# A change to a kernel

A Trainium2 kernel in raw Bass. Each change is traced through the code before it is run; then its result is given, and at the end why.

## The inputs

From the reference program:

~~~python
kernel_name = 'mk_conv_attn_hybrid_d4_conv_nchw256_r4_0a10c4'
~~~

The reference program's inputs, by name, type and shape:

~~~text
x: float32 [8, 64, 16, 16]
L0_conv_w_off: float32 [27, 64, 3, 3]
L0_conv_b_off: float32 [27]
L0_conv_w_dcn: float32 [64, 64, 3, 3]
L0_conv_b_dcn: float32 [64]
L1_conv_phi_w: float32 [24, 256]
L1_conv_phi_b: float32 [24]
L1_conv_rms_w: float32 [256]
L1_conv_alpha_pre: float32 [1]
L1_conv_alpha_post: float32 [1]
L1_conv_alpha_res: float32 [1]
L1_conv_conv_w: float32 [64, 64, 3, 3]
L1_conv_conv_b: float32 [64]
L2_attn_w_qkv: float32 [64, 1536]
L2_attn_w_proj: float32 [512, 64]
L2_attn_b_proj: float32 [64]
L2_ffn_Wg: float32 [64, 8]
L2_ffn_bg: float32 [8]
L2_ffn_W1: float32 [8, 64, 256]
L2_ffn_b1: float32 [8, 256]
L2_ffn_W2: float32 [8, 256, 64]
L2_ffn_b2: float32 [8, 64]
L3_attn_Wp: float32 [32, 64]
L3_attn_bp: float32 [32]
L3_attn_Wg: float32 [1, 32]
L3_ffn_gate_w: float32 [64, 16]
L3_ffn_gate_b: float32 [16]
L3_ffn_w1: float32 [16, 64, 128]
L3_ffn_w2: float32 [16, 64, 128]
L3_ffn_w3: float32 [16, 128, 64]
~~~

## The kernel

This version passes the check below. Parts that the changes do not touch are left out, as marked.

~~~python
from contextlib import ExitStack
import numpy as np
import concourse.bass as bass
from concourse import mybir
ALU = mybir.AluOpType
ACT = mybir.ActivationFunctionType
AX = mybir.AxisListType
F32 = mybir.dt.float32
F32R = mybir.dt.float32r
B, C, HH, WW = 8, 64, 16, 16
S = HH * WW
P = 128
# ... lines 13 to 25 left out
E2, HID2 = 8, 256
E3, HID3 = 16, 128
A3 = 32
WINDOW = 16
NEG = -1e30
EPS5 = 1e-5
def layout(*fields):
    at, where = 0, {}
    for name, width in fields:
        where[name] = slice(at, at + width)
        at += width
    return where, at
CONST, NCONST = layout(("ident", P), ("pair_mean", P), ("half_mean", P), ("base", PT * 2 * TAPS), ("grid", WW),
                       ("causal", 2 * P), ("band", P), ("band_prev", P), ("sel_half", P), ("sel_image", J),
                       ("desc", E3), ("neg_half", 4), ("euler", 4), ("part_sum", 2 * NOFF), ("halves", C))
W64, NW64 = layout(("w_dcn", TAPS * C), ("conv_b", 1), ("b_dcn", 1), ("phi", STREAMS * NPHI), ("rms", STREAMS),
                   ("wg2", E2), ("wp", A3), ("wg3", E3))
WCV, NWCV = layout(("w_off", TAPS * NOFF), ("w_conv", TAPS * C))
WAT, NWAT = layout(("q", HPAIRS * 2 * C), ("k", HPAIRS * C), ("v", HPAIRS * 2 * C), ("p", HPAIRS * C))
W128, NW128 = layout(("b1", 2 * E2), ("w2_2", 2 * E2 * C), ("w3", E3 * C), ("b2", E2 // 2))
ROWS, NROWS = layout(("b_off", NOFF), ("b_proj", C), ("bg2", E2), ("bp", A3), ("wg", A3), ("bg3", E3),
                     ("phi_b", NPHI), ("alpha", 3))
CHUNK = 4
CW = CHUNK * P
NEXP = E2 * HID2
PIECE = 256
def shape_constants():
    c = np.zeros((P, NCONST), np.float32)
    p = np.arange(P)
    c[:, CONST["ident"]] = np.eye(P)
    c[:, CONST["pair_mean"]] = (p[:, None] // 2 == p[None] // 2) * 0.5
    c[:, CONST["half_mean"]] = (p[:, None] // C == p[None] // C) / C
    base = np.zeros((P, PT, TAPS, 2), np.float32)
    for pt in range(PT):
        s = pt * P + p
        for k in range(TAPS):
            base[:, pt, k, 0] = s // WW - 1 + k // 3
            base[:, pt, k, 1] = s % WW - 1 + k % 3
    c[:, CONST["base"]] = base.reshape(P, -1)
    c[:, CONST["grid"]] = np.arange(WW)
    c[:, CONST["causal"]] = np.concatenate([np.zeros((P, P)), np.where(p[None] <= p[:, None], 0.0, NEG)], 1)
    c[:, CONST["band"]] = (p[:, None] <= p[None]) & (p[:, None] > p[None] - WINDOW)
    c[:, CONST["band_prev"]] = p[:, None] - P > p[None] - WINDOW
    c[:B, CONST["sel_half"]] = np.arange(B)[:, None] // J == p[None] // C
    c[:B, CONST["sel_image"]] = np.arange(B)[:, None] % J == np.arange(J)[None]
    c[:, CONST["desc"]] = E3 - np.arange(E3)
    c[:, CONST["neg_half"]] = -0.5
    c[:, CONST["euler"]] = np.e
    c[:, CONST["part_sum"]] = (p[:, None] % (2 * NOFF) == np.arange(2 * NOFF)) & (p[:, None] < 4 * NOFF)
    c[:, CONST["halves"]] = p[:, None] % C == np.arange(C)[None]
    return c
# ... lines 77 to 90 stand in the diff
def attention_fills(s):
    a, i = divmod(s, HEADS)
    out = []
    if s == GATES_AT:
        out.append(("gS", 0))
    if s == DIAG_AT:
        out.append(("cB", 0))
    if s == 0:
        out.append(("q", 0, 1))
    if a + 1 < IMAGES and i in projections_at(a):
        out.append(projections(a + 1)[projections_at(a).index(i)])
    i -= 2 * (a == 0)
    if s in YA_AT:
        out.append(("yA", YA_AT.index(s) + 1))
    if s in XT_AT:
        out.append(("xT", XT_AT.index(s) + 2))
    if i == 6 and a >= 3 and a % 2 == 1:
        out.append(("yB", (a - 3) // 2))
    if i == 7 and a >= 3 and a % 2 == 1:
        out.append(("gB", (a - 3) // 2))
    if i == 1 and a in (4, 6):
        out.append(("zB", (a - 4) // 2))
    return out
FIRST_FILLS = {0: (("zB", 2),), 1: (("tB", 0),), 2: (("tB", 1),), 4: (("tB", 2),), 5: (("yB", 3),), 6: (("gB", 3),), 7: (("zB", 3),),
               10: (("fC", 0),), 13: (("yC", 0),), 15: (("tB", 3),), 16: (("pC", 0),), 18: (("wC", 0),), 19: (("fC", 1),),
               21: (("yD", 0),), 22: (("gD", 0),), 23: (("yC", 1),), 24: (("pC", 1),), 25: (("zD", 0),), 26: (("fC", 2),),
               28: (("wC", 1),), 29: (("tD", 0),), 31: (("yD", 1),)}
SECOND_FILLS = {0: (("gD", 1),), 2: (("yC", 2), ("pC", 2),), 3: (("zD", 1), ("fC", 3),), 5: (("wC", 2),), 6: (("tD", 1),),
                8: (("yD", 2), ("gD", 2),), 9: (("zD", 2),), 11: (("yC", 3),), 12: (("pC", 3),), 13: (("fE", 0), ("tD", 2),),
                15: (("oT", 0), ("wC", 3),), 19: (("yD", 3),), 21: (("gD", 3),), 22: (("zD", 3), ("fE", 1), ("oT", 1),), 23: (("tD", 3),),
                26: (("fE", 2),), 29: (("oT", 2),)}
PAIRS2, PAIRS3 = E2 // 2, E3 // 2
UNITS2, UNITS3 = 4 * PAIRS2, 4 * PAIRS3
HID_BANKS = (0, 1, 2, 6)
OUT_BANKS = (3, 4)
SILU_BANKS = (0, 2)
V_BANKS = (1, 6, 5)
WIDE = 4
STORE_AT = 7
FIRST_PROJECTIONS = [("q", 0, 0), ("v", 0, 0)]
FILLS = [("xT", 0), ("yA", 0)] + FIRST_PROJECTIONS + [("xT", 1)]
for _s in range(STEPS):
    FILLS += attention_fills(_s)
for _fills in (FIRST_FILLS, SECOND_FILLS):
    for _n in sorted(_fills):
        FILLS += _fills[_n]
FILLS += [("fE", 3), ("oT", 3)]
TRIPLE = 3
ST_TAPS = 6
X1_AT = (5, 8)
# ... lines 141 to 150 left out
FILL = {name: n for n, name in enumerate(FILLS)}
def hybrid_kernel(nc, x, w64, wcv, wat, w128, wexp, rows, consts, out):
    with ExitStack() as ctx:
# ... lines 154 to 168 left out
        X = sb("X", J, S)
# ... lines 170 to 177 left out
        lnst = sb("lnst", 3, NT)
# ... lines 179 to 205 left out
        with ExitStack() as early:
# ... lines 207 to 222 left out
            prods = [tensor(early, f"prod{n}", PT * 2, TRIPLE, S)[:] for n in range(3)]
        prods.append(Y2[:].rearrange("p t c -> p (t c)").rearrange("p (b k q) -> p b k q", b=2 * PT, k=TRIPLE))
# ... lines 225 to 276 left out
        dve_step = sem("dve_step")
# ... lines 278 to 308 left out
        st_copied = sem("st_copied")
# ... lines 310 to 353 left out
        lnvar_ready = sem("lnvar_ready")
        lninv_ready = sem("lninv_ready")
# ... lines 356 to 387 left out
        T_BANKS = (1, 2, 3, 4, 0, 7)
# ... lines 389 to 438 left out
        def _(pool):
# ... lines 440 to 582 left out
            def top_power():
                tops[0] += 1
                pool.wait_ge(top_diff_ready, tops[0])
                nc.gpsimd.tensor_tensor(tg[:, 5, 0:CHUNK], c_("euler"), tg[:, 4, 0:CHUNK], ALU.pow).then_inc(top_exp_ready, 1)
            zs = [0]
            def z_power():
                zs[0] += 1
                pool.wait_ge(z_ready, zs[0])
                nc.gpsimd.tensor_tensor(tg[:, 6, 16:16 + CHUNK], c_("euler"), tg[:, 6, 0:CHUNK], ALU.pow).then_inc(ez_ready, 1)
            def fold(buf, width, tiles):
                settle()
                while width > C:
                    width //= 2
                    step(nc.gpsimd.tensor_tensor(buf[:, :, 0:width], buf[:, :, 0:width], buf[:, :, width:2 * width], ALU.add))
                    settle()
                tt = T[:, tiles, :]
                nc.gpsimd.tensor_tensor(tt, tt, buf[:, :, 0:C], ALU.add).then_inc(fold_done, 1)
                pool.wait_ge(fold_done, folds[0] + 1)
                folds[0] += 1
            folds = [0]
            sums = [0]
            def add_unit(u):
                c, p = divmod(u, PAIRS2) if u < UNITS2 else divmod(u - UNITS2, PAIRS3)
                if p == 0:
                    return
                pool.wait_ge(combined, u + 1)
                if sums[0]:
                    pool.wait_ge(acc_added, sums[0])
                nc.gpsimd.tensor_tensor(acc[:, c % 2], acc[:, c % 2], weighted[:, u % 2], ALU.add).then_inc(acc_added, 1)
                sums[0] += 1
            def split_stage(m):
                pool.wait_ge(stage_loaded, 32 * (m + 1))
                for at in range(0, NEXP, PIECE):
                    step(nc.gpsimd.tensor_copy(WH[:, m, at:at + PIECE], stage[:, at:at + PIECE]))
                settle()
                for at in range(0, NEXP, PIECE):
                    nc.gpsimd.tensor_tensor(WL[:, m, at:at + PIECE], stage[:, at:at + PIECE], WH[:, m, at:at + PIECE].bitcast(F32),
                                            ALU.subtract).then_inc(stage_split, 1)
            pool.wait_ge(rows_loaded, 16)
            def add_proj_bias(c, n):
                pool.wait_ge(centered_ready, n)
                tt = T[:, 4 * c:4 * c + 4, :]
                step(nc.gpsimd.tensor_tensor(tt, tt, rw[:, ROWS["b_proj"]].unsqueeze(1).to_broadcast([P, CHUNK, C]), ALU.add))
            for s in range(STEPS + 2):
                a, i = divmod(s, HEADS)
                if 0 <= s < len(POOL_HALVES) - 1:
                    half_steps(POOL_HALVES[s], POOL_HALVES[s + 1])
                if s == 0:
                    batch_gates(1)
                if s == len(POOL_HALVES) - 1:
# ... lines 633 to 640 stand in the diff
                for n in ((0, 1) if s == 21 else (a - 1,) if i == 1 and a > 2 else ()):
                    pool.wait_ge(heads_normed, 2 * n + 2)
                    settle()
                    fold(pr8[:, 2 * (n % 2):2 * (n % 2) + 2], HEADS * C, slice(2 * n, 2 * n + 2))
                if s in SPLIT_AT:
                    split_stage(SPLIT_AT.index(s))
                if s in (38, 54):
                    top_power()
                if i == 7 and a in (2, 4, 6):
                    ln_power((a - 2) // 2)
            top_power()
            ln_scale(3)
            for u in range(UNITS2):
                add_unit(u)
                if u == 3:
                    top_power()
                    ln_scale(0)
                if u == 6:
                    z_power()
                if u == 7:
                    ln_scale(0)
                if u == 9:
                    ln_scale(1)
                if u == 10:
                    top_power()
                if u == 12:
                    z_power()
                if u == 13:
                    ln_scale(1)
                    ln_scale(2)
            for r in range(UNITS3):
                if r >= 1:
                    add_unit(UNITS2 + r - 1)
                if r == 2:
                    top_power()
                    z_power()
                if r == 6:
                    ln_scale(2)
                if r == 8:
                    ln_scale(3)
                if r == 10:
                    top_power()
                if r == 11:
                    z_power()
                if r == 15:
                    ln_scale(3)
                if r == 19:
                    top_power()
        @block.scalar
        def _(act):
# ... lines 691 to 767 left out
            for i in range(TAP_STEPS):
                if i >= ST_TAPS:
                    act.wait_ge(tap_done, i - ST_TAPS + 1)
                for h in range(2):
                    m = 2 * i + h
                    act.wait_ge(st_ready, m + 1)
                    nc.scalar.activation(ST[:, i % ST_TAPS, h].rearrange("p t s -> p (t s)"), PS[:, T_BANKS[m % 6], :],
                                         ACT.Copy).then_inc(st_copied, 1)
# ... lines 776 to 806 left out
            for s in range(STEPS + 1):
# ... lines 808 to 823 left out
                if s < STEPS:
                    if s == GATES_AT:
                        batch_bias(1)
                    for name in attention_fills(s):
# ... lines 828 to 859 left out
            for n in range(4 * UNITS2):
# ... lines 861 to 889 left out
                if n == 43:
                    y_evac("yD", 0)
# ... lines 892 to 901 left out
                if n == 63:
                    y_high(1, True)
                    y_evac("yD", 1)
            for n in range(4 * E3):
# ... lines 906 to 917 left out
                if n == 17:
                    copy_rows("tD", 1)
                    y_high(2, True)
                    y_evac("yD", 2)
# ... lines 922 to 935 left out
                if n == 39:
                    y_evac("yD", 3)
# ... lines 938 to 947 left out
        def _(dve):
# ... lines 949 to 1113 left out
            for j in range(J):
# ... lines 1115 to 1122 left out
                for t in range(TAPS // TRIPLE):
                    unit = 3 * j + t
                    if unit >= len(prods):
                        dve.wait_ge(st_ready, 2 * TRIPLE * (unit - len(prods) + 1))
                    for b in range(2 * PT):
                        hk = hats[:, 4 * j + b].rearrange("p (k c) q -> p c k q", c=2)[:, :, TRIPLE * t:TRIPLE * (t + 1)]
                        nc.vector.tensor_tensor(prods[unit % len(prods)][:, b].rearrange("p k (a b) -> p k a b", a=HH),
                                                hk[:, 0].unsqueeze(3).to_broadcast([P, TRIPLE, HH, WW]),
                                                hk[:, 1].unsqueeze(2).to_broadcast([P, TRIPLE, HH, WW]), ALU.mult).then_inc(prod_ready, 1)
# ... lines 1132 to 1184 left out
            def ln_center(c):
                ts = slice(4 * c, 4 * c + 4)
                settle()
                step(nc.vector.tensor_reduce(lnst[:, 0, ts], T[:, ts], AX.X, ALU.add))
                settle()
                nc.vector.scalar_tensor_tensor(Y[:, ts], lnst[:, 0, ts].unsqueeze(2).to_broadcast([P, CHUNK, C]), -1.0 / C, T[:, ts],
                                               ALU.mult, ALU.add).then_inc(centered_ready, 1)
            def ln_variance(c):
                ts = slice(4 * c, 4 * c + 4)
                norms[0] += 1
                dve.wait_ge(centered_ready, norms[0])
                step(nc.vector.tensor_tensor(Y2[:, ts, 0:C], Y[:, ts], Y[:, ts], ALU.mult))
                settle()
                step(nc.vector.tensor_reduce(lnst[:, 1, ts], Y2[:, ts, 0:C], AX.X, ALU.add))
                settle()
                nc.vector.tensor_scalar(lnst[:, 1, ts], lnst[:, 1, ts], 1.0 / C, EPS5, ALU.mult, ALU.add).then_inc(lnvar_ready, 1)
            def ln_stats(c):
                ln_center(c)
                ln_variance(c)
# ... lines 1204 to 1212 left out
            def ln_both(c):
                ts = ln_ready(c)
                nc.vector.tensor_tensor(Y2[:, ts, 0:2 * C].rearrange("p t (r c) -> p t r c", r=2), Y[:, ts].unsqueeze(2).to_broadcast([P, CHUNK, 2, C]),
                                        lnst[:, 2, ts].unsqueeze(2).unsqueeze(3).to_broadcast([P, CHUNK, 2, C]), ALU.mult).then_inc(y2_ready, 1)
# ... lines 1217 to 1235 left out
            ln_center(0)
            ln_variance(0)
            copy_square(1)
            ln_both(0)
# ... lines 1240 to 1288 left out
                ex = tg[:, 5, 0:CHUNK]
                tops[0] += 1
                dve.wait_ge(top_exp_ready, tops[0])
                step(nc.vector.tensor_scalar(w1, ex, 1.0, None, ALU.add))
                settle()
                step(nc.vector.reciprocal(w1, w1))
                settle()
                step(nc.vector.tensor_tensor(mk, ex, w1, ALU.mult))
                settle()
                step(nc.vector.tensor_tensor(h1, h1, wide(w1, E), ALU.mult))
                step(nc.vector.tensor_tensor(l2, l2, wide(mk, E), ALU.mult))
                settle()
                nc.vector.tensor_tensor(gate[:, 0 if E == E2 else 1, 4 * c:4 * c + 4, 0:E], h1, l2, ALU.add).then_inc(gate_ready, 1)
                dve.wait_ge(gate_ready, tops[0])
            def take_fills(s):
                for what in attention_fills(s):
                    if what[0] in ("yA", "yB", "zB"):
                        ln_evac(*what)
                    elif what[0] == "xT":
                        take_tokens(what[1])
                    elif what[0] == "cB":
                        dve.wait_ge(misc_filled, FILL["cB", 0] + 1)
                        nc.vector.tensor_copy(CB[:, BATCHES[1], 0], PS[:, 7, 0:2]).then_inc(misc_free, 1)
                        dve.wait_ge(misc_free, FILL["cB", 0] + 1)
                    elif what[0] == "gB":
                        take_logits(*what, rw[:, ROWS["bg2"]], E2)
            for s in range(STEPS):
                a, g = divmod(s, HEADS)
                dve.wait_ge(scores_ready, s + 1)
                if s >= 3:
                    dve.wait_ge(probs_ready, s - 2)
                nc.vector.tensor_tensor_reduce(MS[:, s % 3, 0:P], PS[:, s % 2, 0:P], c_("causal")[:, P:2 * P], -SCALE, 1e30,
                                               ALU.add, ALU.min, nmx[:, s % 3, 0:1])
                nc.vector.tensor_tensor_reduce(MS[:, s % 3, P:3 * P], PS[:, s % 2, P:3 * P], c_("causal"), -SCALE, 1e30,
                                               ALU.add, ALU.min, nmx[:, s % 3, 1:2]).then_inc(masked_ready, 1)
                if s in MID_INVERSE:
                    inverse()
                if s >= 1:
                    take_fills(s - 1)
                if s == 0:
                    take_tokens(1)
                    copy_logits(1)
                if s == 2:
                    gate_inverse(1)
                if s == GATES_AT + 1:
                    add_conv(2)
                    add_conv(3)
                if s == DIAG_AT + 1:
                    second_residual(2)
                    second_residual(3)
                if g == 3 and a >= 1:
# ... lines 1340 to 1351 stand in the diff
                        ln_center(a // 2 - 1)
                    if g == 1:
                        ln_variance(a // 2 - 1)
                    if g == 5:
                        ln_out(a // 2 - 1)
                if s in END_INVERSE:
                    inverse()
                if s in (37, 53):
                    top_first("gB", s // 16 - 2, E2)
                if s in (38, 54):
                    top_second(E2)
                if s in (42, 58):
                    top_gate(s // 16 - 2, E2)
            def combine(u):
                if u < UNITS2:
                    c, p = divmod(u, PAIRS2)
                    dve.wait_ge(out2_done, 2 * (u + 1))
                else:
                    c, p = divmod(u - UNITS2, PAIRS3)
                    dve.wait_ge(out3_done, u - UNITS2 + 1)
                dve.wait_ge(gate_spread[u % WIDE], 32 * (u // WIDE + 1))
                if u >= 2:
                    dve.wait_ge(acc_added, added(u - 1))
                to = weighted[:, u % 2] if p else acc[:, c % 2]
                if u < UNITS2:
                    nc.vector.scalar_tensor_tensor(to, PS[:, OUT_BANKS[u % 2], :], wk[:, W128["b2"]][:, p:p + 1], gate_wide[:, u % WIDE],
                                                   ALU.add, ALU.mult).then_inc(combined, 1)
                else:
                    nc.vector.tensor_tensor(to, PS[:, OUT_BANKS[u % 2], :], gate_wide[:, u % WIDE], ALU.mult).then_inc(combined, 1)
            def take_sum(name, c):
                dve.wait_ge(misc_filled, FILL[name, c] + 1)
                tt = T[:, 4 * c:4 * c + 4, :]
                nc.vector.tensor_tensor(tt, tt, PS[:, 7, 0:CHUNK * C].rearrange("p (t c) -> p t c", c=C), ALU.add).then_inc(misc_free, 1)
                dve.wait_ge(misc_free, FILL[name, c] + 1)
            take_fills(STEPS - 1)
            normalise(IMAGES - 1, 1)
            top_first("gB", 2, E2)
            top_second(E2)
            top_gate(2, E2)
            dve.wait_ge(fold_done, IMAGES)
            ln_stats(3)
            def window_bias(c):
                dve.wait_ge(misc_filled, FILL["pC", c] + 1)
                bank = PS[:, 7, 0:2 * CHUNK * A3].rearrange("p (t r a) -> p r t a", r=2, a=A3)
                step(nc.vector.tensor_tensor(PJ[:], bank[:, 0], rw[:, ROWS["bp"]].unsqueeze(1).to_broadcast([P, CHUNK, A3]), ALU.add))
                settle()
                nc.vector.tensor_tensor(PJ[:], bank[:, 1], PJ[:], ALU.add).then_inc(misc_free, 1)
            def window_logits(c):
                dve.wait_ge(tanh_done, c + 1)
                step(nc.vector.tensor_tensor(PJ[:], PJ[:], rw[:, ROWS["wg"]].unsqueeze(1).to_broadcast([P, CHUNK, A3]), ALU.mult))
                settle()
# ... lines 1403 to 1422 left out
            for u in range(UNITS2):
# ... lines 1424 to 1432 left out
                if u == 4:
                    take_sum("fC", 0)
                    ln_center(0)
                    ln_variance(0)
# ... lines 1437 to 1443 left out
                if u == 8:
                    window_add(0)
                    ln_center(0)
                    ln_variance(0)
                    take_sum("fC", 1)
                    ln_center(1)
                if u == 9:
                    ln_variance(1)
# ... lines 1452 to 1464 left out
                if u == 13:
                    window_add(1)
                    ln_center(1)
                    ln_variance(1)
                    ln_center(2)
                    ln_variance(2)
                if u == 14:
                    ln_low(1)
            for r in range(UNITS3):
                for i in range(2):
# ... lines 1475 to 1486 left out
                    if r == 8 and i == 0:
                        ln_center(3)
                    if r == 9 and i == 0:
                        ln_variance(3)
# ... lines 1491 to 1502 left out
                    if r == 5 and i == 1:
                        top_gate(1, E3)
                        window_add(2)
                        ln_center(2)
# ... lines 1507 to 1512 left out
                    if r == 16 and i == 1:
                        ln_center(3)
# ... lines 1515 to 1528 left out
                if r == 6:
                    ln_variance(2)
# ... lines 1531 to 1538 left out
                if r == 16:
                    ln_variance(3)
# ... lines 1541 to 1547 left out
        def _(pe):
            mm = nc.tensor.matmul
            def keep_awake(bank, times, width):
                for _ in range(times):
                    mm(PS[:, bank, 0:width], ident, cst[:, 0:width], start=True, stop=True)
# ... lines 1553 to 1555 left out
            keep_awake(1, 2, 2 * P)
# ... lines 1557 to 1574 left out
            for ip in range(NP):
                j, pt = divmod(ip, PT)
                for h in range(2):
# ... lines 1578 to 1582 left out
                        pe.wait_ge(u_copied_dve, U_DVE.index(m) + 1)
                    hs = slice(h * C, (h + 1) * C)
                    px = slice(pt * P, (pt + 1) * P)
                    for r, (gg, ww) in enumerate(((GH, DH), (GH, DL), (GL, DH))):
                        for a in range(2):
                            ins = mm(PS[:, 1 + 2 * (n % 3) + a, 0:288], gg[hs, j, px], ww[hs, a * 288:(a + 1) * 288],
                                     start=(r == 0), stop=(r == 2))
                    ins.then_inc(u_ready, 1)
            def interpolate(v):
                j, k = divmod(v, TAPS)
                pe.wait_ge(st_copied, 2 * v + 2)
                if k == 0 and j >= 2:
                    pe.wait_ge(x1_tile_ready, j - 1)
                if k == 0 and j == 3:
                    pe.wait_ge(logits_ready, 1)
                for qt in range(PT):
                    for h in range(2):
                        ins = mm(PS[h * C:(h + 1) * C, 5 + j % 2, 0:S], U[:, 4 * j + 2 * qt + h, k * C:(k + 1) * C],
                                 ST[:, v % ST_TAPS, h, qt], start=(k + qt == 0), stop=(k + qt == TAPS))
                ins.then_inc(tap_done, 1)
            pe.wait_ge(u_copied, len(U_ACT))
            pe.wait_ge(u_copied_dve, len(U_DVE))
            def group_means(b):
                pe.wait_ge(x1_moments_ready, b + 1)
                at = (256, 0)[b]
                mm(PS[:, SMALL_BANK[b], at:at + 4], c_("pair_mean"), mv[:, 1, BATCHES[b]].rearrange("p j m -> p (j m)"), start=True,
                   stop=True).then_inc(x1_group_ready, 1)
            def square_means(b):
                pe.wait_ge(sq_ready, b + 1)
                at = (264, 8)[b]
                mm(PS[:, SMALL_BANK[b], at:at + 2], c_("half_mean"), small[:, 20 + 2 * b:22 + 2 * b], start=True, stop=True).then_inc(q_ready, 1)
            def coefficients(b):
                pe.wait_ge(pb_ready, 2 * b + 2)
                at = (272, 16)[b]
                mm(PS[0:B, LOGIT_BANK[b], at:at + NPHI], PB[:], weff[:], start=True, stop=True).then_inc(coef_ready, 1)
            spread = cst[0:B, CONST["sel_half"]]
            def conv(r, lo, hi):
                pe.wait_ge(g2_ready, 2 * r + 2)
                if r == 1 and lo == 0:
                    pe.wait_ge(conv_added, 2)
                for k in range(lo, hi):
                    ky, kx = divmod(k, 3)
                    ins = mm(PS[:, 5, :], w_conv[:, k, :], G2[r][:, :, ky:ky + HH, kx:kx + WW], start=(k == 0), stop=(k == TAPS - 1))
                if hi == TAPS:
                    ins.then_inc(conv_ready, 1)
            for i in range(TAP_STEPS):
                j, k = divmod(i, TAPS)
                if i == PE_GROUP:
                    group_means(0)
                if i == PE_SQUARE:
# ... lines 1633 to 1638 stand in the diff
                    m = 2 * i + h
                    if m >= 6:
                        pe.wait_ge(st_copied, m - 5)
                    for qt in range(PT):
                        for pt in range(PT):
                            ins = nc.tensor.transpose(PS[:, T_BANKS[m % 6], (2 * qt + pt) * P:(2 * qt + pt + 1) * P],
                                                      prods[i // TRIPLE % len(prods)][:, 2 * pt + h, k % TRIPLE, qt * P:(qt + 1) * P], ident)
                    ins.then_inc(st_ready, 1)
                if i % TRIPLE == TRIPLE - 1 and i >= TRIPLE:
                    for v in range(i - 2 * TRIPLE + 1, i - TRIPLE + 1):
                        interpolate(v)
                if i in CONV_AT:
                    if i == CONV_AT[0]:
                        pe.wait_ge(conv_block_loaded, 32)
                        pe.wait_ge(x1_tile_ready, 3)
                    n = CONV_AT.index(i)
                    conv(0, n * TAPS // len(CONV_AT), (n + 1) * TAPS // len(CONV_AT))
            for v in range(TAP_STEPS - TRIPLE, TAP_STEPS):
                interpolate(v)
            pe.wait_ge(st_copied, 2 * TAP_STEPS)
            pe.wait_ge(wat_loaded, 16)
            pe.wait_ge(v3_ready, 1)
            mm(PS[:, 7, 32:36].rearrange("p (j k) -> p j k", k=2), spread, V3[0:B, 0, BATCHES[0], 1:3], start=True, stop=True).then_inc(cb_ready, 1)
            for part, bank, (stationary, moving) in ((0, 1, ("q", "k")), (1, 3, ("v", "p"))):
                for g in range(HEADS):
                    odd, hp = divmod(g, HPAIRS)
                    hs = slice(odd * C, (odd + 1) * C)
                    ins = mm(PS[:, bank + odd, hp * C:(hp + 1) * C], wa[hs, WAT[stationary]][:, hp * P:(hp + 1) * P],
                             wa[hs, WAT[moving]][:, hp * C:(hp + 1) * C], start=True, stop=True)
# ... lines 1668 to 1673 stand in the diff
            def take(*name):
                assert FILLS[fills[0]] == name, (FILLS[fills[0]], name)
                if fills[0]:
                    pe.wait_ge(misc_free, fills[0])
                else:
                    pe.wait_ge(cb_copied, 2)
                fills[0] += 1
            def transpose_x(j):
                pe.wait_ge(x2_ready, j + 1)
                take("xT", j)
                for pt in range(PT):
                    ins = nc.tensor.transpose(PS[:, 7, pt * P:(pt + 1) * P], X1[:, j, pt * P:(pt + 1) * P], ident)
                ins.then_inc(misc_filled, 1)
            yts = [0]
# ... lines 1688 to 1695 stand in the diff
            def project(name):
                kind, a, i = name
                take(*name)
                for r in range(2):
                    rs = slice(r * C, (r + 1) * C)
                    if kind == "q":
                        g = 4 * i + 2 * r
                        ins = mm(PS[:, 6 + r, 0:S], AV[rs, g * C:(g + 2) * C], YA[rs, a * S:(a + 1) * S], start=True, stop=True)
                    else:
                        ins = mm(PS[:, 6 + r, :], YA[rs, (2 * a + r) * P:(2 * a + r + 1) * P], AV[rs, 512:1024], start=True, stop=True)
                ins.then_inc(misc_filled, 1)
            def small_projection(name, c, weight, width):
                take(name, c)
                at, n = SW[weight][0], 2 * width
                for q in range(CHUNK):
                    t = 4 * c + q
                    ins = mm(PS[:, 7, q * n:(q + 1) * n], YTs[:, t * P:(t + 1) * P], sw[:, 2 * at:2 * at + n], start=True, stop=True)
                ins.then_inc(misc_filled, 1)
            def window(c):
                pe.wait_ge(wx_ready, c + 1)
                take("wC", c)
                n = 2 * (C + 1)
                wxv = WX[:].rearrange("p (h t) c -> p t h c", t=PT)
                mm(PS[:, 7, 0:n], c_("band"), wxv[:, 0], start=True, stop=True)
                mm(PS[:, 7, n:2 * n], c_("band"), wxv[:, 1], start=True, stop=False)
                mm(PS[:, 7, n:2 * n], c_("band_prev"), wxv[:, 0], start=False, stop=True).then_inc(misc_filled, 1)
            def token_sum(name, c):
                late = name == "fE" and c == 3
                if late:
                    pe.wait_ge(acc_added, added(UNITS2 + UNITS3 - 1))
                else:
                    pe.wait_ge(acc_added, added(PAIRS2 * (c + 1) if name == "fC" else UNITS2 + PAIRS3 * (c + 1)))
                take(name, c)
                for q in range(CHUNK):
                    ins = mm(PS[:, 7, q * C:(q + 1) * C], acc[:, c % 2, q * P:(q + 1) * P], c_("halves"), start=True, stop=not late)
                    if late:
                        if q == 0:
                            pe.wait_ge(combined, UNITS2 + UNITS3)
                        ins = mm(PS[:, 7, q * C:(q + 1) * C], weighted[:, (UNITS2 + UNITS3 - 1) % 2, q * P:(q + 1) * P], c_("halves"), start=False, stop=True)
                ins.then_inc(misc_filled, 1)
            def result(c):
                pe.wait_ge(misc_free, FILL["fE", c] + 1)
                take("oT", c)
                for h in range(2):
                    t = 4 * c + 2 * h
                    ins = nc.tensor.transpose(PS[:, 7, h * P:(h + 1) * P], T[:, t:t + 2, :].rearrange("p t c -> p (t c)"), ident)
                ins.then_inc(misc_filled, 1)
            def scores(s):
                a, g = divmod(s, HEADS)
                if g % 4 == 0:
                    pe.wait_ge(misc_free, FILL["q", a, g // 4] + 1)
                if s >= 2:
                    pe.wait_ge(masked_ready, s)
                for qt in range(PT):
                    cols = slice(0, P) if qt == 0 else slice(P, 3 * P)
                    for h in range(2):
                        hs = slice(h * C, (h + 1) * C)
# ... lines 1753 to 1760 stand in the diff
            pe.wait_ge(av_copied, 1)
            pe.wait_ge(misc_free, FILL["yA", 0] + 1)
            project(FIRST_PROJECTIONS[0])
            conv(1, CONV_SPLIT[1], CONV_SPLIT[2])
            scores(0)
            project(FIRST_PROJECTIONS[1])
            coefficients(1)
            conv(1, CONV_SPLIT[2], CONV_STEPS[0])
            transpose_x(1)
            for s in range(STEPS + 2):
                if 1 <= s <= STEPS:
                    v = s - 1
                    pe.wait_ge(probs_ready, v + 1)
                    if v >= 2:
                        pe.wait_ge(pT_copied, v - 1)
                    for k in range(3):
                        ins = nc.tensor.transpose(PS[:, 2 + v % 2, k * P:(k + 1) * P], PR[:, v % 3, k * P:(k + 1) * P], ident)
                    ins.then_inc(pT_ready, 1)
                if s % 2 == 1 and s + 1 < STEPS:
                    scores(s + 1)
                if s < len(CONV_STEPS) - 1:
                    conv(1, CONV_STEPS[s], CONV_STEPS[s + 1])
                if s >= 2:
                    v = s - 2
                    a, g = divmod(v, HEADS)
                    if v == 4:
                        pe.wait_ge(conv_added, J)
                    if g % 4 == 0 and a >= 1:
                        pe.wait_ge(heads_normed, 2 * a - 1 + g // 4)
                    if g == 0:
                        pe.wait_ge(misc_free, FILL["v", a, 0] + 1)
                    pe.wait_ge(pT_copied, v + 1)
                    vh = slice(g * C, (g + 1) * C)
                    o = PS[:, 4 + g // 4, (g % 4) * P:(g % 4 + 1) * P]
                    mm(o[:, 0:C], PTs[:, v % 3, 0:P], VV[:, a % 2, 0, vh], start=True, stop=True)
# ... lines 1796 to 1802 stand in the diff
                            transpose_y(*what)
                        elif what[0] == "xT":
                            transpose_x(what[1])
                        elif what[0] == "gS":
                            pe.wait_ge(v3_ready, 2)
                            take(*what)
                            mm(PS[:, 7, 0:4].rearrange("p (j k) -> p j k", k=2), spread, V3[0:B, 1, BATCHES[1], 1:3], start=True,
                               stop=True).then_inc(misc_filled, 1)
                        elif what[0] == "cB":
                            pe.wait_ge(v3_diag_ready, 2)
                            take(*what)
                            mm(PS[:, 7, 0:2], spread, V3[0:B, 1, BATCHES[1], 0], start=True, stop=True).then_inc(misc_filled, 1)
                        else:
                            pe.wait_ge(swl_ready, 3)
                            small_projection(*what, "wg2", E2)
            def more(what):
                kind, c = what
                if kind in ("yB", "yC", "yD", "zB", "zD"):
                    transpose_y(kind, c)
                elif kind == "gB":
                    small_projection(kind, c, "wg2", E2)
                elif kind == "pC":
                    small_projection(kind, c, "wp", A3)
                elif kind == "gD":
                    small_projection(kind, c, "wg3", E3)
                elif kind == "wC":
                    window(c)
                elif kind in ("tB", "tD"):
                    gate_turn(kind, c)
                elif kind in ("fC", "fE"):
                    token_sum(kind, c)
                else:
                    result(c)
            def gate_turn(name, c):
                m, E = (0, E2) if name == "tB" else (1, E3)
                pe.wait_ge(gate_ready, 4 * m + c + 1)
                take(name, c)
                for q in range(CHUNK):
                    ins = mm(PS[0:E, 7, q * P:(q + 1) * P], gate[:, m, 4 * c + q, 0:E], ident, start=True, stop=True)
                ins.then_inc(misc_filled, 1)
            def split_pair(banks, m, tiles, c):
                cs = slice(c * CW, (c + 1) * CW)
                for k, (w, ys) in enumerate(((WH, (YTs, YX)), (WL, (YTs, YX)), (WH, (YX, YTs)))):
                    for i in range(2):
                        hs = slice(i * C, (i + 1) * C)
                        ins = mm(PS[:, banks[i], :], w[hs, m, tiles[i] * P:(tiles[i] + 1) * P], ys[i][hs, cs], start=(k == 0), stop=(k == 2))
                return ins
            def first_out(q):
                u, ht = divmod(q, 2)
                if ht == 0 and u >= 2:
                    pe.wait_ge(combined, u - 1)
                pe.wait_ge(gelu_done, 2 * q + 2)
                for i in range(2):
                    r = tile2(u, 2 * ht + i)
                    ins = mm(PS[i * C:(i + 1) * C, OUT_BANKS[u % 2], :], wk[:, W128["w2_2"]][:, r * C:(r + 1) * C],
                             hid[:, (2 * q + i) % 4], start=(ht == 0), stop=(ht == 1))
                ins.then_inc(out2_done, 1)
# ... lines 1860 to 1865 stand in the diff
                    ins = mm(PS[i * C:(i + 1) * C, OUT_BANKS[u % 2], :], wk[:, W128["w3"]][:, e * C:(e + 1) * C],
                             hid[:, (2 * r + i) % 4], start=True, stop=True)
                ins.then_inc(out3_done, 1)
            pe.wait_ge(masked_ready, STEPS)
            pe.wait_ge(stage_split, 3 * (NEXP // PIECE))
            pe.wait_ge(w128_loaded, 16)
            for q in range(2 * UNITS2):
                u, ht = divmod(q, 2)
                c = u // PAIRS2
                if q % (2 * PAIRS2) == 0:
                    pe.wait_ge(misc_free, FILL["zB", c] + 1)
                if q >= 2:
                    pe.wait_ge(gelu_done, 2 * q - 2)
                if q == 1:
                    pe.wait_ge(heads_normed, 2 * IMAGES)
                split_pair([HID_BANKS[(2 * q + i) % 4] for i in range(2)], 0, [tile2(u, 2 * ht + i) for i in range(2)], c).then_inc(hid2_ready, 1)
                if q >= 1:
                    first_out(q - 1)
                for what in FIRST_FILLS.get(q, ()):
                    more(what)
            first_out(2 * UNITS2 - 1)
            for r in range(UNITS3):
                c, p = divmod(r, PAIRS3)
                if p == 0:
                    pe.wait_ge(misc_free, FILL["zD", c] + 1)
                for a in range(2):
                    if r == 0:
                        pe.wait_ge(gelu_done, 4 * UNITS2 - 1 + a)
                    elif a == 0:
                        pe.wait_ge(silu_done, 2 * r)
                    else:
                        pe.wait_ge(prod3_done, 2 * r - 1)
                    split_pair([(SILU_BANKS[i], V_BANKS[(2 * r + i) % 3])[a] for i in range(2)], 1 + a, [2 * p + i for i in range(2)], c).then_inc(hid3_ready, 1)
                if r >= 1:
                    second_out(r - 1)
                for what in SECOND_FILLS.get(r, ()):
                    more(what)
            second_out(UNITS3 - 1)
            token_sum("fE", 3)
            result(3)
def pack(widths, total, parts, height):
    a = np.zeros((height, total), np.float32)
    for name, v in parts.items():
        a[:, widths[name]] = np.asarray(v).reshape(height, -1)
    return a
def kernel(**inputs):
    import concourse.bacc as bacc
    from concourse.bass_utils import run_bass_kernel_spmd
    i = {k: np.asarray(v) for k, v in inputs.items()}
    def taps(w):
        return w.transpose(1, 2, 3, 0).reshape(C, -1)
# ... lines 1917 to 1951 left out
~~~

## The check

Each version is built for the chip and then run in the instruction-level simulator with its race detector on. The run must end, and the outputs must be finite and agree with the reference within bounds. A version can fail by a data race, a semaphore race, a deadlock, NaN or inf, wrong values, a read of memory that it has not written, or a refusal by the build. The simulator fills memory that was never written with NaN and refuses most reads of bytes that still belong to an earlier tile.

## Change 1, to the kernel above

~~~diff
--- before.py
+++ after.py
@@ -77,14 +77,14 @@
 IMAGES, STEPS = B, B * HEADS
 def projections(a):
     return [("q", a, 0), ("q", a, 1), ("v", a, 0)]
-DIAG_AT, XT_AT, YA_AT = 21, (22, 29), (7, 27, 38)
+DIAG_AT, XT_AT, YA_AT = 22, (23, 29), (7, 28, 38)
 DVE_HALVES = 0
 GATES_AT = 4
 POOL_HALVES = tuple(min(40, 2 * s) for s in range(21))
-MID_INVERSE, END_INVERSE = range(2, 22), range(1, 21)
+MID_INVERSE, END_INVERSE = range(2, 22), (1, *range(3, 22))
 def assisted(n):
     return True
-POWER_1 = 3
+POWER_1 = 2
 SPLIT_AT = (25, 33, 41)
 def projections_at(a):
     return {0: (2, 4, 6), 3: (5, 6, 7)}.get(a, (1, 3, 5))
@@ -633,8 +633,8 @@
                     trace()
                     add_proj_bias(0, 1)
                     add_proj_bias(1, 2)
-                if s in (POWER_1, 23, 32):
-                    c = {POWER_1: 1, 23: 2, 32: 3}[s]
+                if s in (POWER_1, 24, 32):
+                    c = {POWER_1: 1, 24: 2, 32: 3}[s]
                     if c > 1:
                         add_proj_bias(c, {2: 3, 3: 5}[c])
                     ln_power(c)
@@ -1340,12 +1340,12 @@
                     normalise(a - 1, 1)
                 if g == 7:
                     normalise(a, 0)
-                if s in (2, 23, 31):
-                    ln_center({2: 1, 23: 2, 31: 3}[s])
-                if s in (3, 24, 32):
-                    ln_variance({3: 1, 24: 2, 32: 3}[s])
-                if s in (5, 26, 34):
-                    ln_both({5: 1, 26: 2, 34: 3}[s])
+                if s in (2, 24, 31):
+                    ln_center({2: 1, 24: 2, 31: 3}[s])
+                if s in (3, 25, 32):
+                    ln_variance({3: 1, 25: 2, 32: 3}[s])
+                if s in (5, 27, 34):
+                    ln_both({5: 1, 27: 2, 34: 3}[s])
                 if a in (3, 5, 7):
                     if g == 0:
                         dve.wait_ge(fold_done, a - 1)
@@ -1633,6 +1633,9 @@
                     square_means(0)
                 if i == PE_COEF:
                     coefficients(0)
+                if i == TRIPLE:
+                    pe.wait_ge(st_copied, 1)
+                    keep_awake(T_BANKS[0], 4, 2 * P)
                 if k % TRIPLE == 0:
                     pe.wait_ge(prod_ready, 4 * (i // TRIPLE + 1))
                 for h in range(2):
@@ -1668,6 +1671,7 @@
             ins.then_inc(av_ready, 1)
             pe.wait_ge(x1_tile_ready, J)
             group_means(1)
+            keep_awake(6, 3, 2 * P)
             pe.wait_ge(v3_diag_ready, 1)
             mm(PS[:, 0, 64:66], spread, V3[0:B, 0, BATCHES[0], 0], start=True, stop=True).then_inc(cb_diag_ready, 1)
             fills = [0]
@@ -1688,8 +1692,10 @@
             def transpose_y(name, c):
                 at = C if name[0] == "z" else 0
                 yts[0] += at == 0
+                take(name, c)
+                if (name, c) == ("yD", 1):
+                    keep_awake(7, 4, 2 * P)
                 pe.wait_ge(y2_ready, yts[0])
-                take(name, c)
                 for q in range(CHUNK):
                     ins = nc.tensor.transpose(PS[:, 7, q * P:(q + 1) * P], Y2[:, 4 * c + q, at:at + P], ident)
                 ins.then_inc(misc_filled, 1)
@@ -1753,8 +1759,10 @@
                         ins = mm(PS[:, h, cols], Q[hs, a % 2, g // 2, qt * P:(qt + 1) * P], YA[hs, a * S:a * S + (qt + 1) * P], start=True, stop=True)
                         if qt == 1:
                             ins.then_inc(scores_ready, 1)
+            keep_awake(6, 1, 2 * P)
             transpose_x(0)
             square_means(1)
+            keep_awake(6, 1, 2 * P)
             conv(1, 0, CONV_SPLIT[0])
             transpose_y("yA", 0)
             conv(1, CONV_SPLIT[0], CONV_SPLIT[1])
@@ -1796,7 +1804,9 @@
                     mm(o[:, C:P], PTs[:, v % 3, P:2 * P], VV[:, a % 2, 0, vh], start=True, stop=False)
                     mm(o[:, C:P], PTs[:, v % 3, 2 * P:3 * P], VV[:, a % 2, 1, vh], start=False, stop=True).then_inc(pv_done, 1)
                 if s < STEPS:
-                    for what in attention_fills(s):
+                    for n, what in enumerate(attention_fills(s)):
+                        if n:
+                            keep_awake(2 + s % 2, 1, 2 * P)
                         if what[0] in ("q", "v"):
                             project(what)
                         elif what[0] in ("yA", "yB", "zB"):
@@ -1860,6 +1870,8 @@
             def second_out(r):
                 u = UNITS2 + r
                 pe.wait_ge(combined, u - 1)
+                if r == 8:
+                    keep_awake(OUT_BANKS[u % 2], 4, 2 * P)
                 pe.wait_ge(prod3_done, 2 * r + 2)
                 for i in range(2):
                     e = 2 * (r % PAIRS3) + i
~~~

### Trace

1. Hunks in order.
 - Constants: `DIAG_AT` 21→22, `XT_AT` (23,29), `YA_AT` (7,28,38). `END_INVERSE` drops 2 and gains 21. `POWER_1` 3→2.
 - Pool: the `add_proj_bias(2)`/`ln_power(2)` branch moves from s=23 to s=24 (`lnst`, `T`, `lnvar_ready`, `lninv_ready`).
 - DVE: `ln_center(2)` 23→24, `ln_variance(2)` 24→25, `ln_both(2)` 26→27.
 - PE: `keep_awake` into `T_BANKS[0]` = bank 1 at tap 3.
 - PE: `keep_awake(6,3,...)` after `group_means(1)`.
 - PE: in `transpose_y`, `take` moves before the `y2_ready` wait; bank 7 filler for ("yD",1).
 - PE: two `keep_awake(6,1,...)` around `transpose_x(0)`.
 - PE: filler into bank `2 + s % 2` between fills of one step.
 - PE: filler into `OUT_BANKS[u % 2]` at `second_out(8)`.

2. Fill order. PE, ACT and DVE all walk `attention_fills(s)`, and `FILLS`/`FILL` are built from it, so the moved entries stay consistent. cB is now filled at PE s=22. DVE takes it at s=23 in `take_fills(22)`, before `second_residual(2)`, guarded by `DIAG_AT + 1` = 23. The order is preserved.

3. Inverse count. Old: 20 mid plus 20 end = 40. New: 20 mid plus 1 + 19 end = 40, equal to the 40 halves in `POOL_HALVES`. Does the delay block `ln_both(1)` at DVE s=5? Inverses finished before it were 1+2+2+2+1 = 8 and are now 1+1+2+2+1 = 7. Pool formerly ran halves 0..7 before `ln_power(1)` at s=3. With `POWER_1 = 2` it runs halves 0..5. One inverse less against two halves less leaves more slack than before. The bodies of `inverse` and `half_steps` are left out, so only this relative margin is claimed.

4. Pool's norm order, from the printed loop. `if s in (POWER_1, 24, 32)` gives c=1 at s=2, c=2 at s=24, c=3 at s=32. At the bottom of the same loop stands `if i == 7 and a in (2, 4, 6): ln_power((a - 2) // 2)`. This fires at s = 2*8+7 = 23 with c=0, at 39 with c=1, at 55 with c=2.
 Before: s=23 ran the upper branch, `ln_power(2)`, and then the lower one, `ln_power(0)`. After: s=23 runs only `ln_power(0)`, and `ln_power(2)` follows at s=24. The two calls have changed places on Pool.

5. Did DVE swap likewise? At s=24 it runs `ln_center(2)` and then, since a=3 and g=0, waits `fold_done` 2 and runs `ln_center(0)`. At s=25 it runs `ln_variance(2)` and then, for g==1, `ln_variance(0)`. The variance order is therefore c = 0 (before the loop), 1 (s=3), 2 (s=25), 0 (s=25), 3 (s=32). `lnvar_ready` reaches 3 on tile group 2 and 4 on group 0. DVE consumes with `ln_both(2)` at s=27 and `ln_out(0)` at s=29 (a=3, g=5). DVE keeps 2 before 0 and Pool now has 0 before 2.

6. Can a wait repair this? The body of `ln_power` is left out. Its argument repeats (c=2 is used at s=24 and at s=55), so c alone cannot fix a semaphore value. `lnvar_ready` counts events in DVE order, as `norms[0]`, `tops[0]` and `zs[0]` do elsewhere.
 With a running count, Pool's `ln_power(0)` at s=23 proceeds at `lnvar_ready` = 3. That value means only that `lnst[:, 1, 8:12]` is complete. Pool then reads `lnst[:, 1, 0:4]`. DVE, straight after, runs `ln_variance(0)`: a `tensor_reduce` into `lnst[:, 1, 0:4]`, then the in-place `tensor_scalar`. Its waits are `centered_ready` 4 and its own `settle`, and no printed line there waits for Pool. The read and the writes are unordered. The Trainium skill's overview describes engines as parallel and ordered only by semaphores.

7. Suppose instead that call waited for the fourth variance. Pool would still finish group 0 first and group 2 second. DVE's `ln_both(2)` is the third consumer of `lninv_ready`, and a count of 3 would then stand for group 0. It would read `lnst[:, 2, 8:12]` while Pool's later `ln_power(2)` writes it. Either reading leaves an unordered pair on `lnst`.

8. Is it a deadlock instead? Pool s=23 needs `lnvar_ready` 3 from DVE s=25. DVE s=24 needs `fold_done` 2, given by Pool s=21 (n = 0, 1). Pool s=24 needs `centered_ready` 3 from DVE s=24. No cycle shows, so the run reaches the race.

9. Bank 1 filler at i=3: `st_copied >= 1` means ACT has read m=0 from bank 1, and the transpose m=6 reuses that bank under `m - 5` = 1. PE program order covers the rest. Closed.

10. Bank 6 fillers: `x1_tile_ready >= J` stands before the first, and interpolation's own reuse, `j - 1`, treats that count as tiles taken. The values of `SMALL_BANK[1]` are left out, so an overlap with `group_means(1)` at columns 0:4 cannot be decided here. The next printed bank 6 user is `project`, on PE.

11. `transpose_y`: both waits still stand before the transposes, and neither releases the other. The bank 7 filler comes after `take`'s `misc_free` wait. `y2_ready` order stays yA0, yA1, yA2, yB0, yA3, with `ln_both(2)` at s=27 for PE s=28. Closed.

12. Bank `2 + s % 2`: the first step with two fills is s=4 (gS plus a projection), bank 2. Bank 2 held v=2, and `pe.wait_ge(pT_copied, v + 1)` with v=s-2=2 waits for 3 copies, so v=2 is out. For s=29 the bank is 3 and v=27 is waited for. The next writer, v=s, comes at s+1 on PE.

13. `second_out(8)`: `combined >= u - 1` means unit u-2 has been read, the same guard as for the real matmul with start=True. Closed.

14. Ranking: the fillers hold as far as printed. The certain defect is the exchanged `ln_power(0)`/`ln_power(2)`, which leaves Pool and DVE unordered on `lnst[:, 1, 0:4]` around DVE s=25, with `lnst[:, 2, 8:12]` exposed next at s=27. Stale statistics would also give wrong values, but the race detector should report the unordered accesses first. The forecast is a data race.

Verdict before the run: it fails with a data race (chance of passing: 4 in 100).

### Result

The version failed with a data race.

~~~text
RaceCondition: Single-core race (core 0)
WRITE(lnst) without proper synchronization with prior op READ(lnst) which is Pool instruction #189, but this WRITE is only synchronized with Pool instructions through #188.
Prior Instruction I-635 :  PL TensorTensor wait:S[lnvar_ready]>=3 out=[dt.float32@lnst_set+32:[[48, 128], [1, 4]]] in=[dt.float32@lnst_set+16:[[48, 128], [1, 4]], dt.float32@cst_set+1096:[[1222, 128], [1, 4]]] op=AluOpType.pow  update:S[lninv_ready]++1
Current Instruction I-2940 : DVE TensorReduce wait:S[dve_step]>=169 out=[dt.float32@lnst_set+16:[[48, 128], [1, 4]]] in=[dt.float32@Y2_set:[[3072, 128], [192, 4], [1, 64]]] op=AluOpType.add axis=AxisListType.X  update:S[dve_step]++1
~~~

## Trying a fix

Steps 4 to 6 found it: Pool's I-635 waits `lnvar_ready` 3 yet reads `lnst_set+16`, group 0, which DVE's I-2940 then writes. Pool must again take group 2 before group 0; moving its branch back to s=23 does that and leaves DVE's new schedule.

~~~diff
--- before.py
+++ after.py
@@ -634,6 +634,6 @@
                     add_proj_bias(0, 1)
                     add_proj_bias(1, 2)
-                if s in (POWER_1, 24, 32):
-                    c = {POWER_1: 1, 24: 2, 32: 3}[s]
+                if s in (POWER_1, 23, 32):
+                    c = {POWER_1: 1, 23: 2, 32: 3}[s]
                     if c > 1:
                         add_proj_bias(c, {2: 3, 3: 5}[c])
~~~

Pool's power at count 3 now takes group 2 and the one at count 4 takes group 0, which matches DVE's variances at s=25. Pool may block at s=23 until then, but DVE there needs only `fold_done` 2, given at Pool s=21, so no cycle shows. The remaining risk is a second fault in the later fillers or in the two centers that now precede `ln_variance(2)`; it looks small. Chance of passing: 87 in 100.

The patched version passed the check.

The run confirms that the patch cures the race: Pool and DVE again take the groups in one order. It was not run on a chip. The patch gives up Pool's shift to s=24. "DVE there needs only `fold_done` 2" is too strong: `dve.wait_ge(scores_ready, s + 1)` and the `probs_ready` wait stand at each such step. "Must" holds while DVE's order and the running counts stay. The message prints only the wait for 3; the wait for 4 is inferred, since the body of `ln_power` is left out. No run tested the filler hunks alone.

## Why change 1 failed

A wait on a running count names no group, so where the consumer's n-th call waits for count n, its calls must follow the order in which the producer raises the count. The message shows such a wait, for 3, in the call that reads group 0. Before the change, one Pool step ran the upper branch before the lower one.

A chip could be harmed (not run): the Trainium skill's overview says engines run in parallel and unsynced access is a real hazard, so Pool could take stale or half-updated statistics.

The trace in hindsight. The forecast was right: steps 4 to 6 decided the case. Steps 6 and 7 worked without the body of `ln_power`, which is left out; the printed wait settles the running count of step 6 and drops step 7's supposition of a wait for the fourth variance. Step 10 left `SMALL_BANK[1]` open; the patched version keeps that filler and the check raised nothing there. The second exposure, `lnst[:, 2, 8:12]` at `ln_both(2)`, was not reported, and the patched version's restored order removes it.

To carry over. When a call that waits on or raises a running semaphore count is moved to another step, list every such call on both engines, including those from other branches, and check that the count each call waits for still covers the data that the call uses. Where the n-th call waits for count n, the two sequences must match.
